# A change to a kernel

A Trainium2 kernel in raw Bass. Each change is traced through the code before it is run; then its result is given, and at the end why.

## The inputs

From the reference program:

~~~python
kernel_name = 'mk_gnn_resnorm_d1_gnn_r32_e8a216'
_drawn_inputs = setup_inputs
def setup_inputs(seed: int=0):
    np.random.seed(seed)
    _w = jnp.asarray
    def _rec_inputs():
        import jax
        import jax.numpy as jnp
        _gk = jax.random.key(seed)
        x = -0.0005121 + 1.001 * jax.random.normal(jax.random.fold_in(_gk, 1), (3125, 64), jnp.float32)
        _s = jax.random.randint(jax.random.fold_in(_gk, 2), (25000,), 0, 3125, jnp.int32)
        _d = jax.random.randint(jax.random.fold_in(_gk, 3), (25000,), 0, 3125, jnp.int32)
        _loop = jnp.arange(3125, dtype=jnp.int32)
        src = jnp.concatenate([_s, _d, _loop])
        dst = jnp.concatenate([_d, _s, _loop])
        _o = jnp.argsort(dst, stable=True)
        src = src[_o]
        dst = dst[_o]
        edge_weight1 = jax.random.uniform(jax.random.fold_in(_gk, 12), (53125, 1), jnp.float32, 0.0, 0.999999)
        return (x, src, dst, edge_weight1)
    x, src, dst, edge_weight1 = _rec_inputs()
    def _L0_gnn_setup():
        import jax, jax.numpy as jnp
        import numpy as np
        N_NODES = 50000
        N_EDGES = 25000
        NODE_NF = 64
        HIDDEN_NF = 128
        def _linear_params(key, fan_in, fan_out):
            kw, kb = jax.random.split(key)
            bound = 1.0 / np.sqrt(fan_in)
            W = jax.random.uniform(kw, (fan_in, fan_out), minval=-bound, maxval=bound, dtype=jnp.float32)
            b = jax.random.uniform(kb, (fan_out,), minval=-bound, maxval=bound, dtype=jnp.float32)
            return (W, b)
        key = jax.random.key(seed)
        ks = jax.random.split(key, 8)
        h = jax.random.normal(ks[0], (N_NODES, NODE_NF), dtype=jnp.float32)
        row = jax.random.randint(ks[1], (N_EDGES,), 0, N_NODES)
        col = jax.random.randint(ks[2], (N_EDGES,), 0, N_NODES)
        dist = jax.random.uniform(ks[3], (N_EDGES, 1), dtype=jnp.float32)
        eW1, eb1 = _linear_params(ks[4], 2 * NODE_NF + 1, HIDDEN_NF)
        eW2, eb2 = _linear_params(ks[5], HIDDEN_NF, HIDDEN_NF)
        nW1, nb1 = _linear_params(ks[6], HIDDEN_NF + NODE_NF, HIDDEN_NF)
        nW2, nb2 = _linear_params(ks[7], HIDDEN_NF, NODE_NF)
        return {'h': h, 'row': row, 'col': col, 'dist': dist, 'eW1': eW1, 'eb1': eb1, 'eW2': eW2, 'eb2': eb2, 'nW1': nW1, 'nb1': nb1, 'nW2': nW2, 'nb2': nb2}
    _L0_gnn_all = _L0_gnn_setup()
    _L0_gnn_in = {k: v for k, v in _L0_gnn_all.items() if k in ('eW1', 'eb1', 'eW2', 'eb2', 'nW1', 'nb1', 'nW2', 'nb2')}
    del _L0_gnn_all
    return {'x': x, 'src': src, 'dst': dst, 'edge_weight1': edge_weight1, 'L0_gnn_eW1': _L0_gnn_in['eW1'], 'L0_gnn_eb1': _L0_gnn_in['eb1'], 'L0_gnn_eW2': _L0_gnn_in['eW2'], 'L0_gnn_eb2': _L0_gnn_in['eb2'], 'L0_gnn_nW1': _L0_gnn_in['nW1'], 'L0_gnn_nb1': _L0_gnn_in['nb1'], 'L0_gnn_nW2': _L0_gnn_in['nW2'], 'L0_gnn_nb2': _L0_gnn_in['nb2']}
def setup_inputs(seed=0):
    import zlib
    import numpy as np
    out = dict(_drawn_inputs(seed))
    spreads = {}
    factors = {'edge_weight1': 39.441, 'L0_gnn_nb1': 4.257}
    for name, (base, spread) in spreads.items():
        noise = np.random.default_rng([zlib.crc32(name.encode()), seed]).standard_normal(out[name].shape)
        drawn = base * np.exp(spread * noise) if base else spread * noise
        out[name] = jnp.asarray(drawn.astype(out[name].dtype))
    for name, factor in factors.items():
        out[name] = (out[name] * factor).astype(out[name].dtype)
    return out
~~~

## The kernel

This version passes the check below. Parts that the changes do not touch are left out, as marked.

~~~python
from contextlib import ExitStack
import concourse.bass as bass
from concourse import mybir
F32 = mybir.dt.float32
BF16 = mybir.dt.bfloat16
I32 = mybir.dt.int32
ALU = mybir.AluOpType
ACT = mybir.ActivationFunctionType
AX = mybir.AxisListType
ENG = mybir.EngineType
NODES, NF, HID = 3125, 64, 128
EDGES = 53125
LO = 125
WIN = NODES // LO
EP = 125
ECOL = EDGES // EP
SLOT = 128
GT = 4
SPLITS = 3
EPS = 1e-5
ROUND = 1.5 * 2.0 ** 23
LOAD = [50, 30, 38, 44, 48, 54, 54, 54, 53]
CHUNKS = len(LOAD)
COL0 = [sum(LOAD[:k]) for k in range(CHUNKS)]
EVEN = [n + n % 2 for n in LOAD]
# ... lines 26 to 37 left out
V = 4
# ... lines 39 to 42 left out
HOT_RING = 5
SORTS = 3
# ... lines 45 to 50 left out
def chunk_of(g):
    for k in range(CHUNKS):
        if GT * (g + 1) <= SURE[k]:
            return k
    return CHUNKS - 1
def batches(k):
    return [(a, min(BATCH, LOAD[k] - a)) for a in range(0, LOAD[k], BATCH)]
MATCH, SCAN, TOTAL, OFFSET, SUM, SLOTS, DEST, WINDOW, SORT, READ, CARRY, CLOSE, ENCODE, NODE_X, RESIDUAL, CARRIED = (
# ... lines 59 to 70 left out
def plan():
# ... lines 72 to 78 left out
    at(TENSOR, 4, (DEST, 2, 0))
    at(VECTOR, 5, (SUM, 2, 1), (DEST, 2, 0), (SLOTS, 2, 0))
    at(TENSOR, 5, (WINDOW, 2, 0))
    at(TENSOR, 6, (CARRY, 2, 0))
    at(VECTOR, 6, (WINDOW, 2, 0))
# ... lines 84 to 86 left out
    at(TENSOR, 9, (OFFSET, 3, 0))
    at(VECTOR, 10, (OFFSET, 3, 0), (SUM, 3, 0))
    at(TENSOR, 10, (DEST, 3, 0))
    at(VECTOR, 11, (DEST, 3, 0), (SUM, 3, 1))
    at(TENSOR, 11, (WINDOW, 3, 0))
    at(VECTOR, 12, (WINDOW, 3, 0), (SLOTS, 3, 0))
# ... lines 93 to 97 left out
    at(TENSOR, 18, (OFFSET, 4, 0))
    at(VECTOR, 19, (OFFSET, 4, 0), (SUM, 4, 0))
    at(TENSOR, 19, (DEST, 4, 0))
    at(VECTOR, 20, (DEST, 4, 0), (SUM, 4, 1))
    at(TENSOR, 20, (WINDOW, 4, 0))
    at(VECTOR, 21, (SLOTS, 4, 0), (WINDOW, 4, 0))
# ... lines 104 to 107 left out
    for k in range(5, CHUNKS):
# ... lines 109 to 112 left out
        at(TENSOR, r - 14, (OFFSET, k, 0))
        at(VECTOR, r - 13, (OFFSET, k, 0))
        at(VECTOR, r - 12, (SUM, k, 0))
        at(TENSOR, r - 12, (DEST, k, 0))
        at(VECTOR, r - 11, (DEST, k, 0), (SUM, k, 1))
        at(VECTOR, r - 10, (SLOTS, k, 0))
        at(TENSOR, r - 10, (WINDOW, k, 0))
        at(VECTOR, r - 9, (WINDOW, k, 0))
# ... lines 121 to 129 left out
assert all((READ, k, 0) in sum((VECTOR.get(s, []) for s in range(SURE[k - 1] // GT - 3)), []) for k in range(1, CHUNKS))
CODED = {0: (0, COL0[1]), 1: (COL0[1], COL0[2]), 2: (COL0[2], ECOL)}
CODED_STEP = {4: 2}
CARRY_AT = {s + 1: k for s, parts in TENSOR.items() for name, k, i in parts if name == CARRY}
SORT_STEP = [-1] * len(batches(0)) + [s for s in sorted(TENSOR) for name, k, i in TENSOR[s] if name == SORT]
SIGNALLED = [n for n, s in enumerate(SORT_STEP) if s < 0 or n + SORTS < len(HOT_STEP) and HOT_STEP[n + SORTS] < s + 2]
BAT0 = [sum(len(batches(j)) for j in range(k)) for k in range(CHUNKS)]
FLUSH_GROUP = FLUSH // GT
TIGHT = FLUSH_GROUP - 4
SPANS = [(max(0, GT * n - FLUSH % GT), GT * n + GT - FLUSH % GT) for n in range(TILES // GT - FLUSH_GROUP)]
# ... lines 140 to 153 stand in the diff
ACT_SQUARES = (1, 3)
SUMMED = (2, 4, 1, 3, 5)
ROWS = [(0, 112), (112, LO)]
def build(nc, x, src, dst, edge_weight, eW1, eb1, eW2, eb2, nW1, nb1, nW2, nb2, out):
    with ExitStack() as ctx:
# ... lines 159 to 164 left out
        q_table = nc.dram_tensor("q_table", [NODES, HID], F32).ap()
        iota_i = sb("iota_i", [128, 512], I32)
        part_i = sb("part_i", [128, 1], I32)
        dest_i = sb("dest_i", [1, V, WIN], I32)
# ... lines 169 to 172 left out
        dest_c = sb("dest_c", [1, V, WIN])
# ... lines 174 to 177 left out
        minus_b = sb("minus_b", [128, 128], BF16)
        before = sb("before", [128, 128])
        ones = sb("ones", [128, 128])
        w1_sb = sb("w1_sb", [2 * NF, 2, 2, HID])
        eb1_sb = sb("eb1_sb", [HID, 1])
        w2_sb = sb("w2_sb", [HID, HID])
        wc_row = sb("wc_row", [1, HID])
        wc_part = sb("wc_part", [SPLITS, SPLITS, HID], BF16)
        b2_sb = sb("b2_sb", [128, HID])
        n1x_sb = sb("n1x_sb", [2 * NF, 2, HID])
        n1a_sb = sb("n1a_sb", [HID, HID])
        nb1_sb = sb("nb1_sb", [HID, 1])
        n2_sb = sb("n2_sb", [HID, NF])
        nb2_sb = sb("nb2_sb", [LO, NF])
        x_sb = sb("x_sb", [LO, WIN * NF])
        xT = sb("xT", [2 * NF, len(PAIRS), LO])
        q_in_sb = sb("q_in_sb", [128, WIN * HID])
        q_sb = q_in_sb[0:LO, :].rearrange("p (b f) -> p b f", b=WIN)
        hx = q_in_sb[:, 0:NODES]
        p_table = sb("p_table", [128, WIN, SPLITS, HID], BF16)
        agg = [sb(f"agg{i}", [HID, NODES]) for i in range(2)]
        src_i = sb("src_i", [EP, ECOL], I32)
        dst_i = sb("dst_i", [EP, ECOL], I32)
        w_in = sb("w_in", [EP, ECOL])
        node_f = sb("node_f", [EP, ECOL])
        lo_f = sb("lo_f", [EP, ECOL])
        lo_t = sb("lo_t", [EP, ECOL])
        win_b = sb("win_b", [EP, ECOL + 1], BF16)
        enc_i = sb("enc_i", [EP, V - 1, ECOL], I32)
        enc_t = sb("enc_t", [EP, 2, ECOL], I32)
        load = sb("load", [EP, ECOL, V, 2], BF16)
# ... lines 209 to 238 left out
        p_at = sb("p_at", [1, TABLE], I32)
# ... lines 240 to 255 left out
        turn_ps = ps("turn_ps", [128, 512])
# ... lines 257 to 281 left out
        nb2_c = const_ps[0:LO, 408:408 + NF]
        mean_c = const_ps[0:LO, 472:472 + WIN]
        def load_c(c):
            return const_ps[0:EP, 192:192 + V * c]
        hid_banks = [flat_ps[0], flat_ps[1]] * 3 + [flat_ps[0]]
        work_ps = layer_ps + [seg_ps]
        names = ("src_in src_rest_in dst_in w_landed x_in w1_in wc_row_in w2_in nodes_in iotas_ready fills_ready zeros_ready "
                 "v_done ident_ready consts_ready b2_in bias_ready agg_clear work_ready work_read wc_in "
                 "wc_ps_ready wc_copied q_stored enc_ready rest_coded rest_step load_ready "
                 "totals_ready offsets_ready dest_ready dests_ready upto_ready window_ready window_read rest_ready restT_ready "
                 "to_ready hots_ready sort_mm sorted_ready index_ready sort_read w_split w_full w_parted "
                 "hot_ready w_placed hotT_ps_ready hotT_ready hot32_ready step_ready pre_ready h1_ready e_ready e2_ready seg_ready "
                 "agg_added agg_whole hx_ps_ready hx_ready x_centred hid_ps_ready hid_summed hid_ready y_ready y_read ln_var ln_squared ln_squares ln_sd ln_done ln_inverse ln_first out_stored").split()
        (src_in, src_rest_in, dst_in, w_landed, x_in, w1_in, wc_row_in, w2_in, nodes_in, iotas_ready, fills_ready, zeros_ready,
         v_done, ident_ready, consts_ready, b2_in, bias_ready, agg_clear, work_ready, work_read, wc_in,
         wc_ps_ready, wc_copied, q_stored, enc_ready, rest_coded, rest_step, load_ready,
         totals_ready, offsets_ready, dest_ready, dests_ready, upto_ready, window_ready, window_read, rest_ready, restT_ready,
         to_ready, hots_ready, sort_mm, sorted_ready, index_ready, sort_read, w_split, w_full, w_parted,
         hot_ready, w_placed, hotT_ps_ready, hotT_ready, hot32_ready, step_ready, pre_ready, h1_ready, e_ready, e2_ready, seg_ready,
# ... lines 301 to 303 left out
        HOTS = [2 if k < MERGED else 1 + V for k in range(CHUNKS) for _ in batches(k)]
        FILLS = 6
        def first_done(m):
            return (step_ready, m + 1) if m <= TIGHT else (pre_ready, m - TIGHT)
        def second_done(m):
            return (step_ready, m + 3) if m < TIGHT - 1 else (e_ready, m - TIGHT + 2)
        def seg_done(m):
            return (step_ready, m + 5) if m < TIGHT - 3 else (seg_ready, m - TIGHT + 4)
        def turn_done(g):
            return (hotT_ps_ready, g + 1) if g < 2 else (step_ready, g - 1) if g - 2 <= TIGHT else (hotT_ps_ready, g - TIGHT)
# ... lines 314 to 322 left out
        def _(sp):
            def load_nodes(c0, c1, landed):
                for a, b in ROWS:
                    sp.dma_start(src_i[a:b, c0:c1], src.rearrange("(p t) -> p t", p=EP)[a:b, c0:c1]).then_inc(landed, 16)
            load_nodes(*CODED[0], src_in)
            for a, b in ROWS:
                sp.dma_start(w_in[a:b, :], edge_weight.rearrange("(p t) o -> p (t o)", p=EP)[a:b, :]).then_inc(w_landed, 16)
            for a, b in ROWS:
                sp.dma_start(dst_i[a:b, :], dst.rearrange("(p t) -> p t", p=EP)[a:b, :]).then_inc(dst_in, 16)
            load_nodes(COL0[1], ECOL, src_rest_in)
            sp.dma_start(eb1_sb[:], eb1.rearrange("(f a) -> f a", a=1)).then_inc(w2_in, 16)
            sp.dma_start(wc_row[:], eW1[2 * NF:2 * NF + 1, :]).then_inc(wc_row_in, 16)
            sp.dma_start(w2_sb[:], eW2).then_inc(w2_in, 16)
            sp.dma_start(b2_sb[:], eb2.rearrange("(a f) -> a f", a=1).to_broadcast([128, HID])).then_inc(b2_in, 16)
            for e in range(2):
                sp.dma_start(n1x_sb[NF * e:NF * e + NF, e, :], nW1[0:NF, :]).then_inc(nodes_in, 16)
            sp.dma_start(n1a_sb[:], nW1[NF:NF + HID, :]).then_inc(nodes_in, 16)
            sp.dma_start(nb1_sb[:], nb1.rearrange("(f a) -> f a", a=1)).then_inc(nodes_in, 16)
            sp.dma_start(n2_sb[:], nW2).then_inc(nodes_in, 16)
# ... lines 342 to 348 stand in the diff
            sp.wait_ge(wc_copied, SPLITS)
            sp.dma_start(p_table[LO:128].rearrange("p b s f -> p b (s f)"),
                         wc_part[:].rearrange("p s f -> p (s f)").unsqueeze(1).to_broadcast([SPLITS, WIN, SPLITS * HID])) \
                .then_inc(wc_in, 16)
            for i, (b0, b1) in enumerate(LAST_SPLIT):
                sp.wait_ge(*((ln_done, i) if i else (ln_first, 1)))
                for a, b in ROWS:
                    sp.dma_start(out.rearrange("(p b) f -> p b f", b=WIN)[a:b, b0:b1, :],
                                 yc[a:b, b0:b1, :]).then_inc(out_stored, 16)
            sp.wait_ge(out_stored, 32 * len(LAST_SPLIT))
        @block.scalar
        def _(act):
            A = nc.scalar
            for a, b in ROWS:
                act.dma_start(x_sb[a:b, :], x.rearrange("(p b) f -> p (b f)", b=WIN)[a:b, :]).then_inc(x_in, 16)
            for e in range(2):
                act.dma_start(w1_sb[NF * e:NF * e + NF, :, e, :],
                              eW1[0:2 * NF, :].rearrange("(q p) f -> p q f", q=2)).then_inc(w1_in, 16)
            def clear(t):
                A.activation(t[:], ones[:, 0:1].to_broadcast([HID, NODES]), ACT.Copy, scale=0.0).then_inc(agg_clear, 1)
            act.wait_ge(fills_ready, 1)
            clear(agg[0])
            def twice(values):
                return values.unsqueeze(2).to_broadcast([EP, values.shape[1], 2])
            def high(t, a, b):
                return t[:, a:b].bitcast(BF16).rearrange("p (c e) -> p c e", e=2)[:, :, 1]
            def load_twice(v, a, b):
                t = w_in if v == 0 else enc_i[:, v - 1, :]
                A.activation(load[:, a:b, v, :], twice(high(t, a, b)), ACT.Copy).then_inc(load_ready, 1)
            def load_coded(k):
                act.wait_ge(enc_ready, k + 1)
                for v in range(1, V):
                    load_twice(v, *CODED[k])
            def split_weights(k):
                n, c = FULL[k], COLS[k]
                bank = sort_ps[k % 2]
                act.wait_ge(sort_read, k + 1)
                where = [(starts(k) if k else 0, n, slice(0, n))]
                if k == CHUNKS - 1:
                    where.append((FLUSH, WIN, slice(n, c)))
                parts = [bank[:, 0, :], w_rest[:, 1, :], w_rest[:, 2, :]]
                for s in range(SPLITS):
                    if s == 1:
                        act.wait_ge(w_split, k + 1)
                    for t0, size, cols in where:
                        if cols.start:
                            last.then_inc(w_full, 1)
                            act.wait_ge(w_full, s + 1)
                        last = A.activation(table(w_parts, t0, size, SPLITS)[:, :, s], parts[s][:, cols], ACT.Copy)
                    if s == 0 and k < CHUNKS - 1:
                        A.activation(rest[:], bank[:, :, n:n + WIN], ACT.Copy).then_inc(rest_ready, 1)
                last.then_inc(w_parted, 1)
            def starts(k):
                return nc.values_load_multi_w_load_instructions(
                    queue_i[0:1, k:k + 1], engines=(ENG.Activation,), min_val=0, max_val=EP * COL0[k] // SLOT,
                    skip_runtime_bounds_check_because="no more full tiles than edges / 128")[1][0]
            for n, (q0, q1) in enumerate(PAIR_SPANS):
                act.wait_ge(work_ready, n + 1)
                r = 2 * NF if 2 * q1 <= WIN else NF
# ... lines 408 to 442 stand in the diff
                if g == 0 or chunk_of(g) != chunk_of(g - 1):
                    act.wait_ge(w_parted, chunk_of(g) + 1)
                A.activation(hot[:, g % HOT_RING, :, LO:128], w_parts[:, GT * g:GT * g + GT, :], ACT.Copy).then_inc(w_placed, 1)
            def convert(g):
                if g >= 4:
                    act.wait_ge(*seg_done(g - 4))
                A.activation(hot32[:, g % 4], hot[:, g % HOT_RING, :, 0:LO], ACT.Copy).then_inc(hot32_ready, 1)
            def turned(g):
# ... lines 451 to 453 left out
                if g in CARRY_AT:
                    A.activation(restT[:], restT_ps, ACT.Copy).then_inc(restT_ready, 1)
                A.activation(hotT[:, g % TURNED, :], hotT_ps, ACT.Copy).then_inc(hotT_ready, 1)
            def silu1(m):
# ... lines 458 to 460 left out
                A.activation(h1[:, m % 2, :], pre_of(m)[:], ACT.Silu, bias=eb1_sb[:, 0:1]).then_inc(h1_ready, 1)
            def silu2(m):
# ... lines 463 to 465 left out
                A.activation(e2[:, m % 2, :], e_of(m)[:], ACT.Silu).then_inc(e2_ready, 1)
            def node_x(n):
# ... lines 468 to 470 left out
                A.activation(hx[:, b0 * LO:b1 * LO], hid_banks[n][:, 0:(b1 - b0) * LO], ACT.Copy).then_inc(hx_ready, 1)
            def hidden(n):
# ... lines 473 to 478 left out
                A.activation(hT[:, n % 4, 0:(b1 - b0) * LO] if n else hT_first[:], hid_sb[:, n % 2, 0:(b1 - b0) * LO], ACT.Silu,
                             bias=nb1_sb[:, 0:1]).then_inc(hid_ready, 1)
            def first_squares():
                act.wait_ge(y_read, 1)
                for b in range(*OUT_SPANS[0]):
                    act.wait_ge(ln_var, b)
                    A.activation(square[:], yc[:, b, :], ACT.Square, accum_out=stat[:, 1, b:b + 1]).then_inc(ln_var, 1)
            def squares(i):
                b0, b1 = OUT_SPANS[i]
                act.wait_ge(y_read, i + 1)
                A.activation(squared[:, 1 + ACT_SQUARES.index(i), 0:b1 - b0, :], yc[:, b0:b1, :], ACT.Square).then_inc(ln_squared, 1)
            def deviation(i):
                b0, b1 = LAST_SPLIT[i]
                act.wait_ge(ln_var, OUT_SPANS[0][1])
                act.wait_ge(ln_squares, max(SUMMED.index(j) for j in SUMMED if OUT_SPANS[j][1] <= b1) + 1)
                A.activation(stat[:, 2, b0:b1], stat[:, 1, b0:b1], ACT.Sqrt, bias=eps_sb[:, 0:1],
                             scale=1.0 / NF).then_inc(ln_sd, 1)
            def put_bias(m):
                act.wait_ge(h1_ready, m + 1 if m <= TIGHT else m)
                A.activation(e_of(m)[:].rearrange("p (j f) -> p j f", j=GT), b2_sb[:].unsqueeze(1).to_broadcast([128, GT, HID]),
                             ACT.Copy).then_inc(bias_ready, 1)
            act.wait_ge(b2_in, 16)
            place_weights(0)
            turned(0)
# ... lines 503 to 508 stand in the diff
                    if m == TIGHT + 1:
                        act.wait_ge(e2_ready, m)
                        put_bias(m)
                elif m >= 2:
                    silu2(m - 2)
                for name, k, i in VECTOR.get(m - 1, ()):
                    if name == READ:
                        split_weights(k)
# ... lines 517 to 532 left out
                if m in CODED_STEP:
                    load_coded(CODED_STEP[m])
# ... lines 535 to 548 left out
            act.wait_ge(fills_ready, FILLS)
            A.activation(root[:], eps_sb[:], ACT.Sqrt)
# ... lines 551 to 555 left out
        def _(pool):
# ... lines 557 to 559 left out
            P.iota(dest_i[:], pattern=[[128, V], [1, WIN]], base=0, channel_multiplier=0).then_inc(iotas_ready, 1)
            fills = [(ones[:], 1.0), (run_prev[:], 0.0), (carried[:], 0.0), (win_b[:, ECOL:ECOL + 1], -1.0),
                     (queue_f[:], 0.0), (eps_sb[:], EPS)]
            zeros = [(w1_sb[NF:2 * NF, :, 0, :], 0.0), (w1_sb[0:NF, :, 1, :], 0.0), (xT[NF:2 * NF, len(PAIRS) - 1, :], 0.0),
                     (n1x_sb[NF:2 * NF, 0, :], 0.0), (n1x_sb[0:NF, 1, :], 0.0)]
            P.memset(fills[0][0], 1.0).then_inc(fills_ready, 1)
            pool.wait_ge(fills_ready, 1)
            for n, (t, value) in enumerate(zeros):
# ... lines 568 to 570 left out
            for n, (t, value) in enumerate(fills):
                if n:
                    pool.wait_ge(fills_ready, n)
                    P.memset(t, value).then_inc(fills_ready, 1)
            a, b = COL0[1], ECOL
# ... lines 576 to 583 left out
            P.tensor_scalar(lo_t[:, a:b], lo_f[:, a:b], -float(WIN), None, ALU.mult).then_inc(rest_step, 1)
            P.tensor_scalar(enc_t[:, 1, a:b], lo_f[:, a:b], float(1 << 20), float(TAG + (1 << 20)), ALU.mult, ALU.add)                 .then_inc(rest_coded, 1)
            pool.wait_ge(rest_step, 4)
            P.tensor_tensor(win_b[:, a:b], lo_t[:, a:b], node_f[:, a:b], ALU.add).then_inc(rest_coded, 1)
            pool.wait_ge(q_stored, 64)
# ... lines 589 to 594 stand in the diff
                    P.indirect_dma_start(
                        q_rows[:, g % RING, j, :], None, q_table,
                        bass.IndirectOffsetOnAxis(ap=q_index[:, GT * g + j:GT * g + j + 1], axis=0)
                    ).then_inc(rows_in[g % RING], 16)
            b0, b1 = LAST_SPLIT[0]
            pool.wait_ge(ln_inverse, 1)
            P.tensor_tensor(yc[:, b0:b1, :], yc[:, b0:b1, :],
                            stat[:, 0, b0:b1].unsqueeze(2).to_broadcast([LO, b1 - b0, NF]), ALU.mult).then_inc(ln_first, 1)
        @block.tensor
        def _(pe):
            def mm(o, lhsT, rhs, start, stop, **kw):
                return nc.tensor.matmul(o, lhsT, rhs, start=start, stop=stop, **kw)
            def sort(k, i):
                c, n = COLS[k], BAT0[k] + i
                a, m = batches(k)[i]
                if i == 0 and k:
                    pe.wait_ge(window_read, k + 1)
                pe.wait_ge(hots_ready, sum(HOTS[:n + 1]))
                for b in range(m):
                    last = mm(sort_ps[k % 2][:, :, 0:c], row_hot[:, n % SORTS, b, :], load_hot[:, n % SORTS, b, :, 0:c],
                              a + b == 0, k == 0 and a + b == LOAD[k] - 1)
                if n in SIGNALLED:
                    last.then_inc(sort_mm, 1)
            def part(name, k, i):
                if name == OFFSET:
                    pe.wait_ge(totals_ready, k + 1)
                    mm(earlier_ps[k % 2], before[0:EP, 0:EP], total[:], True, True)
                    mm(all_ps[k % 2], ones[0:EP, 0:EP], total[:], True, True).then_inc(offsets_ready, 1)
                elif name == DEST:
                    pe.wait_ge(dest_ready, k + 1)
                    last = mm(upto_ps[bank_of(k)], tiles_upto[0:1, :], ones[0:1, 0:1], True, True)
                    if k:
                        last = mm(dest_ps[k % 2], dest_row[:].rearrange("p v b -> p (v b)"), ones[0:1, 0:1], True, True)
                    last.then_inc(dests_ready, 1)
                elif name == WINDOW:
                    pe.wait_ge(upto_ready, k + 1)
                    mm(window_ps[bank_of(k)][:, 0:FULL[k]], ones[0:WIN - 1, 0:1], ge[0:WIN - 1, 0:FULL[k]], True, True) \
                        .then_inc(window_ready, 1)
                elif name == SORT:
                    sort(k, i)
                elif name == CLOSE:
                    pe.wait_ge(to_ready, k)
                    pe.wait_ge(restT_ready, k)
                    mm(sort_ps[k % 2][:, :, 0:COLS[k]], restT[:], dest_hot[:, :, 0:COLS[k]], False, True) \
                        .then_inc(sorted_ready, 1)
                elif name == NODE_X:
                    node_x(k)
            pe.wait_ge(x_in, 32)
            pe.wait_ge(ident_ready, 1)
            for n, (q0, q1) in enumerate(PAIR_SPANS):
                for q in range(q0, q1):
                    b0, b1 = PAIRS[q]
                    last = nc.tensor.transpose(work_ps[n % 4][0:(b1 - b0) * NF, (q - q0) * LO:(q - q0 + 1) * LO],
                                               x_sb[:, b0 * NF:b1 * NF], ident_f[0:LO, 0:LO])
# ... lines 649 to 693 stand in the diff
                    pe.wait_ge(hotT_ready, g)
                for j in range(GT):
                    last = nc.tensor.transpose(hotT_ps[:, j * 128:(j + 1) * 128], hot[:, g % HOT_RING, j, :], ident_b[:])
                if g in CARRY_AT:
                    pe.wait_ge(rest_ready, CARRY_AT[g])
                    last = nc.tensor.transpose(restT_ps, rest[:].rearrange("p v b -> p (v b)"), ident_b[:])
                return last
            p_flat = p_table[:].rearrange("p b s f -> p (b s f)")
# ... lines 702 to 707 stand in the diff
                pe.wait_ge(rows_in[m % RING], 16 * GT * (m // RING + 1))
                pe.wait_ge(hotT_ready, m + 1)
                if m >= LAYERS:
                    pe.wait_ge(e2_ready, m - 2 if m <= TIGHT + 1 else m - 1)
                for j in range(GT):
                    o = pre_of(m)[:, j * 128:(j + 1) * 128]
                    mm(o, q_rows[:, m % RING, j, :], ident_f[:], j == 0, False, is_transpose=True, skip_group_check=True)
                    for s in range(SPLITS):
                        last = mm(o, p_flat[:, bass.ds(windows[j] + s * HID, HID)],
                                  hotT[:, m % TURNED, j * 128:(j + 1) * 128], False, s == SPLITS - 1, skip_group_check=True)
                return last
            def second_layer(m):
                pe.wait_ge(h1_ready, m + 1)
                pe.wait_ge(bias_ready, m + 1)
                for j in range(GT):
                    last = mm(e_of(m)[:, j * HID:(j + 1) * HID], h1[:, m % 2, j * 128:(j + 1) * 128], w2_sb[:],
                              False, True, skip_group_check=True)
                return last
            def segment(m):
# ... lines 727 to 730 left out
                for j in range(GT):
                    last = mm(seg_ps[:, j * LO:(j + 1) * LO], e2[:, m % 2, j * HID:(j + 1) * HID],
                              hot32[:, m % 4, j, :], True, True)
                return last
            def x_part(n):
# ... lines 736 to 738 left out
                for first in firsts:
                    q0, q1 = first // 2, (b1 - 1 - first) // 2 + first // 2 + 1
                    last = mm(out[:, first - b0:b1 - b0:2, :], n1x_sb[:, first % 2, :], xT[:, q0:q1, :],
                              first == firsts[0], first == firsts[-1])
                return last
            def node_x(n):
                pe.wait_ge(w_parted, CHUNKS)
# ... lines 746 to 750 left out
            def hidden(n):
# ... lines 752 to 758 left out
                mm(hid_banks[n][:, 0:(b1 - b0) * LO], n1a_sb[:], agg[0][:, b0 * LO:b1 * LO], True, True) \
                    .then_inc(hid_ps_ready, 1)
            def node_out(i):
# ... lines 762 to 766 left out
                    pe.wait_ge(hotT_ready, GROUPS)
                if i >= 4:
                    pe.wait_ge(y_read, i - 2)
                for b in range(b0, b1):
                    at = b - SPANS[n][0]
# ... lines 772 to 788 stand in the diff
            turn(0).then_inc(hotT_ps_ready, 1)
            turn(1).then_inc(hotT_ps_ready, 1)
            for m in range(GROUPS):
                if 2 <= m <= TIGHT:
                    second_layer(m - 2)
# ... lines 794 to 796 left out
                if m + 2 < GROUPS:
                    last = turn(m + 2)
                    if m > TIGHT:
                        last.then_inc(hotT_ps_ready, 1)
                if 4 <= m <= TIGHT:
# ... lines 802 to 807 stand in the diff
                if m == TIGHT:
                    segment(m - 3).then_inc(seg_ready, 1)
                    second_layer(m - 1).then_inc(e_ready, 1)
                    segment(m - 2).then_inc(seg_ready, 1)
                    second_layer(m).then_inc(e_ready, 1)
# ... lines 813 to 830 left out
        def _(dve):
# ... lines 832 to 839 left out
            def then(ins):
                done(mark(ins))
# ... lines 842 to 854 left out
            D.tensor_scalar(minus_b[:], ident_f[:], -1.0, None, ALU.mult).then_inc(consts_ready, 1)
# ... lines 856 to 873 left out
            def part(name, k, i):
# ... lines 875 to 877 left out
                n, m, c0 = LOAD[k], EVEN[k], COL0[k]
# ... lines 879 to 896 left out
                elif name == TOTAL:
                    done(scanned[k, 2])
                    mark(D.tensor_copy(run_end[:], count3[:, :, m - 1]))
                    for a, b in WSPLIT:
                        last = mark(D.tensor_copy(run_prev[:, a + 1:b], count3[:, a:b - 1, m - 1]))
# ... lines 902 to 904 left out
                elif name == OFFSET:
                    dve.wait_ge(offsets_ready, k + 1)
# ... lines 907 to 957 left out
                elif name == DEST:
# ... lines 959 to 964 left out
                    if k:
                        D.tensor_scalar(dest_hot[:, :, 0:COLS[k]],
                                        iota_f[0:V * WIN, :].rearrange("p (v c) -> p v c", v=V)[:, :, 0:COLS[k]],
                                        dest_col[:, 0:1], None, ALU.is_equal).then_inc(to_ready, 1)
                elif name == WINDOW:
                    dve.wait_ge(window_ready, k + 1)
                    t0 = queue(k)
                    where = slice(0, FULL[k]) if k == 0 else bass.ds(t0, FULL[k])
                    mark(D.tensor_scalar(p_at[0:1, where], window_ps[bank_of(k)][:, 0:FULL[k]], float(SPLITS * HID), None, ALU.mult))
                    D.tensor_scalar(agg_at[0:1, where], window_ps[bank_of(k)][:, 0:FULL[k]], float(LO), None,
                                    ALU.mult).then_inc(window_read, 1)
                    dve.wait_ge(window_read, k + 1)
                    if k == CHUNKS - 1:
                        mark(D.tensor_scalar(p_at[0:1, FLUSH:TILES], iota_f[0:1, 0:WIN], float(SPLITS * HID), None, ALU.mult))
                        then(D.tensor_scalar(agg_at[0:1, FLUSH:TILES], iota_f[0:1, 0:WIN], float(LO), None, ALU.mult))
                elif name == SORT:
                    sort(k, i)
                elif name == READ:
                    read_sorted(k)
                elif name == ENCODE:
                    encode(*CODED[k])
            def residual(i):
                wide = [LO, WIN, NF]
                if i == 0:
# ... lines 989 to 992 left out
                    then(D.scalar_tensor_tensor(n2_sb[:], n2_sum[:].to_broadcast([HID, NF]), -1.0 / NF, n2_sb[:], ALU.mult, ALU.add))
# ... lines 994 to 997 left out
                else:
                    D.scalar_tensor_tensor(yc, mean_c.unsqueeze(2).to_broadcast(wide), -1.0 / NF, yc,
                                           ALU.mult, ALU.add).then_inc(x_centred, 1)
            starts = {}
            def queue(k):
                if k and k not in starts:
                    starts[k] = nc.values_load_multi_w_load_instructions(
                        queue_i[0:1, k:k + 1], engines=(ENG.DVE,), min_val=0, max_val=EP * COL0[k] // SLOT,
# ... lines 1006 to 1009 left out
            def sort(k, i):
                c, n = COLS[k], BAT0[k] + i
                a, m = batches(k)[i]
                q, c0 = n % SORTS, COL0[k] + a
                if n >= SORTS:
                    if n - SORTS in SIGNALLED:
                        dve.wait_ge(sort_mm, SIGNALLED.index(n - SORTS) + 1)
# ... lines 1017 to 1030 stand in the diff
                def each(t, width):
                    return t.unsqueeze(2).to_broadcast([EP, m, width // 2, 2])
                made = mark(D.tensor_tensor(pairs(col_hot[:, q, 0:m, 0:c]), iota(c), each(col2[:, a:a + m, :], c), ALU.is_equal))
                D.tensor_tensor(pairs(row_hot[:, q, 0:m, :]), iota(SLOT), each(row2[:, a:a + m, :], SLOT),
                                ALU.is_equal).then_inc(hots_ready, 1)
                done(made)
                if k < MERGED:
                    wide = [EP, m, V, c // 2, 2]
                    D.tensor_tensor(load_hot[:, q, 0:m, :, 0:c].rearrange("p m v (a b) -> p m v a b", b=2),
                                    pairs(col_hot[:, q, 0:m, 0:c]).unsqueeze(2).to_broadcast(wide),
                                    values.unsqueeze(3).to_broadcast(wide), ALU.mult).then_inc(hots_ready, 1)
                    return
                for v in range(V):
                    D.tensor_tensor(pairs(load_hot[:, q, 0:m, v, 0:c]), pairs(col_hot[:, q, 0:m, 0:c]),
                                    each(values[:, :, v, :], c), ALU.mult).then_inc(hots_ready, 1)
            def read_sorted(k):
                n, c = FULL[k], COLS[k]
                bank = sort_ps[k % 2]
                bits = [bank[:, v, 0:c].bitcast(I32) for v in range(V)]
                where = [(queue(k), n, slice(0, n))]
                if k == CHUNKS - 1:
# ... lines 1052 to 1054 left out
                if k == 0:
                    dve.wait_ge(sort_mm, len(batches(0)))
# ... lines 1057 to 1059 left out
                if k == CHUNKS - 1:
# ... lines 1061 to 1125 left out
            def add_out(i):
# ... lines 1127 to 1131 left out
                D.tensor_tensor(yc[:, b0:b1, :], yc[:, b0:b1, :],
                                y_banks[i][0:LO, 0:w * NF].rearrange("p (b f) -> p b f", b=w), ALU.add).then_inc(y_read, 1)
# ... lines 1134 to 1137 left out
            def sum_squares(i):
                b0, b1 = OUT_SPANS[i]
                if i in ACT_SQUARES:
                    dve.wait_ge(ln_squared, ACT_SQUARES.index(i) + 1)
                at = squared[:, 1 + ACT_SQUARES.index(i) if i in ACT_SQUARES else 0, 0:b1 - b0, :]
                D.tensor_reduce(stat[:, 1, b0:b1], at, AX.X, ALU.add).then_inc(ln_squares, 1)
                dve.wait_ge(ln_squares, SUMMED.index(i) + 1)
# ... lines 1145 to 1148 left out
            def scale(i):
                b0, b1 = LAST_SPLIT[i]
                dve.wait_ge(ln_inverse, i + 1)
                D.tensor_tensor(yc[:, b0:b1, :], yc[:, b0:b1, :],
                                stat[:, 0, b0:b1].unsqueeze(2).to_broadcast([LO, b1 - b0, NF]), ALU.mult).then_inc(ln_done, 1)
            dve.wait_ge(fills_ready, FILLS)
# ... lines 1155 to 1239 left out
~~~

## The check

Each version is built for the chip and then run in the instruction-level simulator with its race detector on. The run must end, and the outputs must be finite and agree with the reference within bounds. A version can fail by a data race, a semaphore race, a deadlock, NaN or inf, wrong values, a read of memory that it has not written, or a refusal by the build. The simulator fills memory that was never written with NaN and refuses most reads of bytes that still belong to an earlier tile.

## Change 1, to the kernel above

~~~diff
--- before.py
+++ after.py
@@ -140,14 +140,18 @@
 assert SPANS[-1][1] == WIN
 PAIRS = [(b, min(b + 2, WIN)) for b in range(0, WIN, 2)]
 PAIR_SPANS = [(a, min(a + 4, len(PAIRS))) for a in range(0, len(PAIRS), 4)]
-PARTS = [(s, b, min(b + 4, WIN)) for s in range(1, SPLITS) for b in range(0, WIN, 4)]
 USE_PQ = len(PAIR_SPANS)
-USE_PARTS = USE_PQ + len(PAIRS)
-USES = USE_PARTS + len(PARTS)
-def part_use(s, b1):
-    if s == 0:
-        return USE_PQ + (b1 + 1) // 2 - 1
-    return USE_PARTS + PARTS.index((s, (b1 - 1) // 4 * 4, b1))
+PQ_SLOTS = len(PAIRS) + SPLITS - 1
+def slot_uses():
+    uses, n = {}, USE_PQ
+    for i in range(PQ_SLOTS):
+        for s in range(SPLITS):
+            if 0 <= i - s < len(PAIRS):
+                uses[i - s, s] = n
+                n += 1
+    return uses, n
+PART_USE, USES = slot_uses()
+WC_SLOT = PQ_SLOTS - SPLITS - 2
 OUT_SPANS = [(0, SPANS[1][1])] + SPANS[2:]
 OUTS = len(OUT_SPANS)
 LAST_SPLIT = [(0, 13), (13, 21), (21, WIN)]
@@ -342,7 +346,7 @@
             sp.dma_start(nb2_sb[:], nb2.rearrange("(a f) -> a f", a=1).to_broadcast([LO, NF])).then_inc(nodes_in, 16)
             q_rows_out = q_table.rearrange("(p b) f -> p b f", b=WIN)
             for n0, n1 in ((0, 7), (7, len(PAIRS))):
-                sp.wait_ge(work_read, USE_PQ + n1)
+                sp.wait_ge(work_read, PART_USE[n1 - 1, 0] + 1)
                 b0, b1 = PAIRS[n0][0], PAIRS[n1 - 1][1]
                 for a, b in ROWS:
                     sp.dma_start(q_rows_out[a:b, b0:b1, :], q_sb[a:b, b0:b1, :]).then_inc(q_stored, 16)
@@ -408,35 +412,30 @@
                 A.activation(xT[0:r, q0:q1, :],
                              work_ps[n % 4][0:r, 0:(q1 - q0) * LO].rearrange("p (b l) -> p b l", b=q1 - q0),
                              ACT.Copy).then_inc(work_read, 1)
-            for q, (b0, b1) in enumerate(PAIRS):
+            def copy_pair(q, s):
+                b0, b1 = PAIRS[q]
                 n = b1 - b0
-                act.wait_ge(work_ready, USE_PQ + q + 1)
+                act.wait_ge(work_ready, PART_USE[q, s] + 1)
                 both = work_ps[(USE_PQ + q) % 4][0:LO, 0:2 * n * HID].rearrange("p (q b f) -> p q b f", q=2, b=n)
-                A.activation(p_table[0:LO, b0:b1, 0, :], both[:, 0], ACT.Copy)
-                A.activation(q_sb[:, b0:b1, :], both[:, 1], ACT.Copy).then_inc(work_read, 1)
-                if q == 2:
+                last = A.activation(p_table[0:LO, b0:b1, s, :], both[:, 0], ACT.Copy)
+                if s == 0:
+                    last = A.activation(q_sb[:, b0:b1, :], both[:, 1], ACT.Copy)
+                last.then_inc(work_read, 1)
+            for i in range(PQ_SLOTS):
+                for s in range(SPLITS):
+                    if 0 <= i - s < len(PAIRS):
+                        copy_pair(i - s, s)
+                if i == 2:
                     act.wait_ge(w_landed, 32)
-                    load_twice(0, 0, ECOL)
-                if q == 6:
+                    load_twice(0, *CODED[0])
+                if i == 4:
                     load_coded(0)
-            def copy_part(i):
-                s, b0, b1 = PARTS[i]
-                act.wait_ge(work_ready, USE_PARTS + i + 1)
-                A.activation(p_table[0:LO, b0:b1, s, :],
-                             work_ps[(USE_PARTS + i) % 4][0:LO, 0:(b1 - b0) * HID].rearrange("p (b f) -> p b f", b=b1 - b0),
-                             ACT.Copy).then_inc(work_read, 1)
-            for s in range(SPLITS):
-                if s:
-                    copy_part(s - 1)
-                act.wait_ge(wc_ps_ready, s + 1)
-                A.activation(wc_part[:, s, :], turn_ps[0:SPLITS, 0:HID], ACT.Copy).then_inc(wc_copied, 1)
+                if i >= WC_SLOT and i - WC_SLOT < SPLITS:
+                    act.wait_ge(wc_ps_ready, i - WC_SLOT + 1)
+                    A.activation(wc_part[:, i - WC_SLOT, :], turn_ps[0:SPLITS, 0:HID], ACT.Copy).then_inc(wc_copied, 1)
             clear(agg[1])
-            for i in range(2, len(PARTS)):
-                copy_part(i)
-                if i == 4:
-                    split_weights(0)
-                if i == 9:
-                    load_coded(1)
+            load_twice(0, COL0[1], ECOL)
+            split_weights(0)
             act.wait_ge(w2_in, 32)
             def place_weights(g):
                 act.wait_ge(hot_ready, g + 1)
@@ -503,6 +502,7 @@
             place_weights(1)
             turned(1)
             place_weights(2)
+            load_coded(1)
             for m in range(GROUPS):
                 if m > TIGHT:
                     silu2(m - 1)
@@ -589,6 +589,13 @@
             for g in range(GROUPS):
                 if g == 0 or chunk_of(g) != chunk_of(g - 1):
                     pool.wait_ge(index_ready, chunk_of(g) + 1)
+                if g == 1:
+                    pool.wait_ge(window_ready, 1)
+                if g == 2:
+                    pool.wait_ge(offsets_ready, 2)
+                if g == 3:
+                    pool.wait_ge(step_ready, 1)
+                    pool.wait_ge(window_ready, 2)
                 if g >= RING:
                     pool.wait_ge(*first_done(g - RING))
                 for j in range(GT):
@@ -649,45 +656,39 @@
                 last.then_inc(work_ready, 1)
             pe.wait_ge(w1_in, 32)
             pe.wait_ge(zeros_ready, 3)
-            for q, (b0, b1) in enumerate(PAIRS):
+            def pq(q):
+                b0, b1 = PAIRS[q]
                 n = b1 - b0
-                pe.wait_ge(work_read, max(q // 4, USE_PQ + q - 4) + 1)
+                pe.wait_ge(work_read, (PART_USE[q - 4, SPLITS - 1] if q >= 4 else q) + 1)
                 mm(work_ps[(USE_PQ + q) % 4][0:LO, 0:2 * n * HID].rearrange("p (q b f) -> p q b f", q=2, b=n),
-                   xT[0:n * NF, q, :], w1_sb[0:n * NF, :, 0:n, :], True, True).then_inc(work_ready, 1)
-                if q == 0:
-                    pe.wait_ge(consts_ready, 1)
-                    pe.wait_ge(fills_ready, FILLS)
-                    part(OFFSET, 0, 0)
-            def p_part(i):
-                s, b0, b1 = PARTS[i]
-                u = USE_PARTS + i
-                o = work_ps[u % 4][0:LO, 0:(b1 - b0) * HID]
-                pe.wait_ge(work_read, max(u - 4, part_use(s - 1, b1)) + 1)
-                for b in range(b0, b1, 2):
-                    n = min(2, b1 - b)
-                    mm(o[:, (b - b0) * HID:(b - b0 + n) * HID], xT[0:n * NF, b // 2, :],
-                       w1_sb[0:n * NF, 0, 0:n, :].rearrange("p b f -> p (b f)"), b == b0, False)
-                for t in range(s):
-                    last = mm(o, minus_b[0:LO, 0:LO], p_table[0:LO, b0:b1, t, :], False, t == s - 1)
-                last.then_inc(work_ready, 1)
-            parts = iter(range(len(PARTS)))
-            def p_parts(n):
-                for _ in range(n):
-                    p_part(next(parts))
-            pe.wait_ge(wc_row_in, 16)
-            for s in range(SPLITS):
-                if s:
-                    p_parts(1)
-                    pe.wait_ge(wc_copied, s)
+                   xT[0:n * NF, q, :], w1_sb[0:n * NF, :, 0:n, :], True, False, skip_group_check=True).then_inc(work_ready, 1)
+            def less(q, s):
+                b0, b1 = PAIRS[q]
+                pe.wait_ge(work_read, PART_USE[q, s - 1] + 1)
+                mm(work_ps[(USE_PQ + q) % 4][0:LO, 0:(b1 - b0) * HID], minus_b[0:LO, 0:LO], p_table[0:LO, b0:b1, s - 1, :],
+                   False, s == SPLITS - 1, skip_group_check=True).then_inc(work_ready, 1)
+            def row_split(s):
+                pe.wait_ge(wc_copied, s) if s else pe.wait_ge(wc_row_in, 16)
                 last = mm(turn_ps[0:SPLITS, 0:HID], ones[0:1, 0:SPLITS], wc_row[:], True, s == 0)
                 for t in range(s):
                     last = mm(turn_ps[0:SPLITS, 0:HID], minus_b[0:SPLITS, 0:SPLITS], wc_part[:, t, :], False, t == s - 1)
                 last.then_inc(wc_ps_ready, 1)
-                sort(0, s)
-            for i in range(SPLITS, len(batches(0))):
+            for i in range(PQ_SLOTS):
+                if i < len(PAIRS):
+                    pq(i)
+                for s in range(1, SPLITS):
+                    if 0 <= i - s < len(PAIRS):
+                        less(i - s, s)
+                if i == 0:
+                    pe.wait_ge(consts_ready, 1)
+                    pe.wait_ge(fills_ready, FILLS)
+                    part(OFFSET, 0, 0)
+                if i >= WC_SLOT and i - WC_SLOT < SPLITS:
+                    row_split(i - WC_SLOT)
+                if i >= WC_SLOT:
+                    sort(0, i - WC_SLOT)
+            for i in range(PQ_SLOTS - WC_SLOT, len(batches(0))):
                 sort(0, i)
-                if i in (3, 5, 7):
-                    p_parts(1)
             def turn(g):
                 pe.wait_ge(w_placed, g + 1)
                 if g >= 1:
@@ -702,6 +703,7 @@
             def first_layer(m):
                 if m == 0 or chunk_of(m) != chunk_of(m - 1):
                     pe.wait_ge(w_split, chunk_of(m) + 1)
+                    pe.wait_ge(window_read, chunk_of(m) + 1)
                 windows = nc.values_load_multi_w_load_instructions(
                     p_at[0:1, GT * m:GT * m + GT], engines=(ENG.PE,), min_val=0, max_val=(WIN - 1) * SPLITS * HID,
                     skip_runtime_bounds_check_because="a window's number is a count of 24 comparisons")[1]
@@ -772,17 +774,8 @@
                     h = hT_first[:] if at < 0 else hT[:, n % 4, at * LO:(at + 1) * LO]
                     last = mm(y_banks[i][0:LO, (b - b0) * NF:(b - b0 + 1) * NF], h, n2_sb[:], True, True)
                 last.then_inc(y_ready, 1)
-            p_parts(1)
             part(DEST, 0, 0)
-            p_parts(1)
             part(WINDOW, 0, 0)
-            p_parts(2)
-            part(OFFSET, 1, 0)
-            p_parts(1)
-            part(DEST, 1, 0)
-            p_parts(1)
-            part(WINDOW, 1, 0)
-            p_parts(3)
             pe.wait_ge(work_read, USES)
             pe.wait_ge(wc_in, 16)
             pe.wait_ge(w2_in, 32)
@@ -802,6 +795,10 @@
                     last = segment(m - 4)
                 if m <= TIGHT:
                     last.then_inc(step_ready, 1)
+                if m == 0:
+                    part(OFFSET, 1, 0)
+                    part(DEST, 1, 0)
+                    part(WINDOW, 1, 0)
                 for name, k, i in TENSOR.get(m, ()):
                     if name != CARRY:
                         part(name, k, i)
@@ -1017,14 +1014,11 @@
                     else:
                         dve.wait_ge(step_ready, SORT_STEP[n - SORTS] + 2)
                 if i == 0:
-                    dve.wait_ge(load_ready, 1 + (V - 1) * (min(k, 2) + 1))
+                    dve.wait_ge(load_ready, V + 1 + (V - 1) * min(k, 2) if k else V)
                     if k:
                         dve.wait_ge(hots_ready, sum(HOTS[:n]))
-                        then(D.tensor_copy(load_c(LOAD[k]), load[:, c0:c0 + LOAD[k], :, :].rearrange("p c v e -> p (c v e)").bitcast(F32)))
-                if k:
-                    values = load_c(LOAD[k])[:, V * a:V * (a + m)].bitcast(BF16).rearrange("p (m v e) -> p m v e", m=m, v=V)
-                else:
-                    values = load[:, c0:c0 + m, :, :]
+                    then(D.tensor_copy(load_c(LOAD[k]), load[:, COL0[k]:COL0[k + 1] if k + 1 < CHUNKS else ECOL, :, :].rearrange("p c v e -> p (c v e)").bitcast(F32)))
+                values = load_c(LOAD[k])[:, V * a:V * (a + m)].bitcast(BF16).rearrange("p (m v e) -> p m v e", m=m, v=V)
                 def iota(width):
                     return iota0_c[:, 0:width].rearrange("p (a b) -> p a b", b=2).unsqueeze(1) \
                         .to_broadcast([EP, m, width // 2, 2])
~~~

### Trace

1. Hunks in order.
 - Constants: `PARTS` and `part_use` go. `slot_uses`, `PART_USE`, `USES` and `WC_SLOT` come.
 - SP: the `q_stored` DMAs wait on `PART_USE[n1 - 1, 0] + 1`.
 - ACT: `copy_pair(q, s)` replaces the two copy loops. `load_twice(0, ...)` is split in two. `split_weights(0)` moves, and `load_coded(1)` goes after `place_weights(2)`.
 - Pool: waits at g = 1, 2, 3 on `window_ready`, `offsets_ready` and `step_ready`.
 - PE: `pq`, `less` and `row_split` over `work_ps` and `turn_ps`. OFFSET/DEST/WINDOW of chunk 1 move to m == 0. `first_layer` waits on `window_read`.
 - DVE `sort`: new `load_ready` counts, and chunk 0 values now pass through `load_c` in `const_ps`.

2. Numbers. WIN = 25 gives 13 pairs, the last being (24, 25). `PAIR_SPANS` has 4 entries, so USE_PQ = 4 and PQ_SLOTS = 15. Uses: slot 0 (0,0)=4; slot 1 (1,0)=5, (0,1)=6; slot 2 (2,0)=7, (1,1)=8, (0,2)=9; slot 12 (12,0)=37, (11,1)=38, (10,2)=39; slot 13 (12,1)=40, (11,2)=41; slot 14 (12,2)=42. USES = 43 and WC_SLOT = 10.

3. Does the increment order match the numbering? PE issues `pq(i)`, `less(i-1,1)`, `less(i-2,2)`, each with one `work_ready`. ACT loops s = 0, 1, 2 over `copy_pair(i - s, s)`, each with one `work_read`. Both follow `slot_uses`. Four transposes and four xT copies precede them, so both totals are 43, which `pe.wait_ge(work_read, USES)` meets.

4. Bank reuse. `pq(q)` writes bank q % 4.
 - q = 0 waits for 1, so the xT copy of bank 0 is done; q = 3 waits for 4.
 - q = 4 waits `PART_USE[0,2] + 1` = 10, so the last reader of bank 0 is done and xT for pairs 4..7 has landed.
 - q = 12 waits for (8,2), number 33, to be read; ACT does that in slot 10. No read is still open when the bank is cleared.

5. Accumulation. `pq` starts the bank with start True and 512 columns (256 for the last pair). `less(q,1)` subtracts part 0 from the left half, and `less(q,2)` then subtracts part 1. The PSUM page of the Trainium skill says a matmul without `first_mm` adds where the bit is set, and only TensorE changes bits; ACT's reads between leave them. No other printed start hits that bank before pq(q+4). The residue P - p0 - p1 is what the old code formed, so values hold. The right half is read only with s == 0.

6. Can ACT read the bank while `less` writes it? `less(q,1)` waits `PART_USE[q,0] + 1`, carried by the later of ACT's two copies, the `q_sb` one. The p_table copy sits ahead of it on ACT, whose queue the skill's PSUM page calls strict FIFO. `less(q,2)` waits for the single s = 1 copy. ACT waits on `work_ready` before each read. Closed both ways.

7. Operands. `minus_b[0:LO, 0:LO]` and p_table are both bf16, output 125 by 256 fp32 in one bank. `consts_ready` and `fills_ready` are awaited in slot 0, before the first `less` in slot 1 and the first `ones` use in slot 10. Zero blocks are covered by `zeros_ready` 3 for the w1 halves and the last xT.

8. `row_split` in slots 10, 11, 12. PE split s waits `wc_copied` s; ACT copies at the same slot with `wc_ps_ready` s + 1. In slot 10 PE also runs `sort(0,0)`, needing DVE hots, which need `load_ready` 4. ACT gives that at slot 4, before it needs anything of slot 10. ACT at slot 4 waits `enc_ready` 1; PE passed OFFSET 0 in slot 0, and the old wait at q == 6 likewise came ahead of every sort. No cycle appears in the printed lines. `sort(0, ...)` gets 0..4 in slots, then 5 upward: each batch once.

9. SP: PART_USE[6,0] = 19 gives 20; PART_USE[12,0] gives 38. Every q_sb copy of pairs 0..6, then 0..12, has a number at or below those, so the stored rows are written. `q_stored` still totals 64.

10. `load_ready`: 1 for `load_twice(0, *CODED[0])`, 4 after `load_coded(0)`, 5 after the rest of weight, 8 after `load_coded(1)`, 11 after `load_coded(2)`. DVE waits V = 4, then 5 + 3 = 8, then 11. Each count implies the slices read; one engine increments it in order.

11. Chunk 0 through `load_c`. Slice 0:50 is 400 bf16, 200 fp32, matching V * 50, columns 192..392 of `const_ps`, below 408 where `nb2_c` starts. The write is fp32, legal in PSUM, and `then` awaits it. The multiply has one PSUM input (`values`) and one SBUF (`col_hot`), within the rule of one PSUM tensor input. The view has the same [m, V, 2] shape as before. Whether another engine touches that bank in the prologue is in left-out lines; printed names show only DVE constants there.

12. Does moving `load_coded(1)` stall DVE? DVE needs 8 at chunk 1's first hots; ACT now gets there only after `place_weights(2)`, which waits for three `hot_ready`. That is safe if DVE makes hots 0..2 before sorting chunk 1. DVE's prologue is left out (1155-1239), so this stays open.

13. The chunk 1 parts now follow `first_layer(0)` and `turn(2)`. PE needs `w_placed` 3 first, so DVE must not block on `offsets_ready` 2 before its third hot. Same unseen lines. `first_layer` gains `window_read` chunk + 1: for chunk 0 it replaces the order the earlier `upto_ready` 2 would give, since p_at of WINDOW 0 is written ahead of the increment on DVE. For chunk 1, WINDOW 1 is issued in m = 0, well before chunk 1's first group.

14. Pool: g = 1 waits `window_ready` 1, issued before the step loop. g = 2 waits `offsets_ready` 2, after `first_layer(0)`, which needs only ring slot 0. g = 3 waits `step_ready` 1 and `window_ready` 2, both in iteration 0. PE needs rows 1, 2, 3 only in iterations 1, 2, 3. No cycle with PE.

15. PE tail: `part(DEST,0,0)` and WINDOW follow all of chunk 0's sorts, and `turn(0)` still follows `wc_in`, so `turn_ps` is free. `split_weights(0)` waits `sort_read` 1, which follows sorts that precede nothing ACT still owes.

16. Weighing. The printed counts, banks and values all agree. The riskiest new access is `less(q, s)` writing a bank ACT reads, closed by `pe.wait_ge(work_read, PART_USE[q, s - 1] + 1)`; for p_at it is the new `window_read` wait. What remains is a possible deadlock from DVE's unseen prologue order (steps 12, 13). The forecast is a pass, with deadlock the likeliest alternative.

Verdict before the run: it passes the check (chance of passing: 73 in 100).

### Result

The version passed the check. It also gave the right result on a Trainium2 chip.

## Why change 1 passed

A near version failed with a data race:

~~~text
RaceCondition: Single-core race (core 0)
READ(p_at) without proper synchronization with prior op WRITE(p_at) which is DVE instruction #105, but this READ is only synchronized with DVE instructions through #103.
Prior Instruction I-16865 : DVE TensorScalarPtr wait:S[window_ready]>=1 out=[dt.int32@p_at_set:[[512, 1], [1, 49]]] in=[dt.float32@sort_ps1_set+128:[[512, 1], [1, 49]], 384] op0=AluOpType.mult reverse0=False op1=AluOpType.bypass reverse1=False apply_transpose=False is_tensor_scalar_addr=False is_scalar_tensor_tensor=False is_tensor_tensor_scan=False negate_second_output=False  update:S[v_done]++1
[cut]
~~~

From that version to this one:

~~~diff
--- before.py
+++ after.py
@@ -704,4 +704,5 @@
                 if m == 0 or chunk_of(m) != chunk_of(m - 1):
                     pe.wait_ge(w_split, chunk_of(m) + 1)
+                    pe.wait_ge(window_read, chunk_of(m) + 1)
                 windows = nc.values_load_multi_w_load_instructions(
                     p_at[0:1, GT * m:GT * m + GT], engines=(ENG.PE,), min_val=0, max_val=(WIN - 1) * SPLITS * HID,
~~~

The easiest break is the read of `p_at` in `first_layer(0)`. Before the change, PE ran `part(OFFSET, 1, 0)`, `part(DEST, 1, 0)` and `part(WINDOW, 1, 0)` ahead of the step loop. Their waits on DVE, such as `upto_ready` 2, likely put PE past DVE's WINDOW 0 writes; the DVE order is left out. The change moves those parts to `if m == 0:`, after `first_layer(0)`, and so loses that order.

The near version shows it. DVE #105 writes 49 words of `p_at` from `window_ps` and updates only `v_done`, while PE's read is ordered only through #103. `w_split` therefore does not cover the write.

The added `pe.wait_ge(window_read, chunk_of(m) + 1)` does. `window_read` is raised by the `agg_at` write, the next DVE instruction after the `p_at` write in WINDOW. The deciding rule is the message's: a read must be synchronized with the prior write. The PSUM page adds that VectorE's queue is strict FIFO.

The recycled `work_ps` banks also hold: each `less` waits for ACT's copy of the preceding part, and `pq(q)` waits for the last copy of pair q - 4. This version passed in the simulator and gave the right result on a chip.

The trace in hindsight. The forecast was right. Step 13 decided it: it found that `window_read` replaces the order that the earlier `upto_ready` 2 would give, which is the line that the near version lacks.

Step 7 is false at "before the first `ones` use in slot 10": `part(OFFSET, 0, 0)` already uses `ones[0:EP, 0:EP]` in slot 0, after the same waits. Step 3 is loose at "Four transposes": PE issues 13 transposes, one for each pair, in four groups with one `work_ready` each, so its total of 43 stands.

Steps 11, 12 and 13 rested on left-out lines: other users of the `const_ps` bank, DVE's prologue order, and the third `hot_ready`. The result settles the deadlock doubt of steps 12 and 13, since the run ended, and shows no race on that bank. Uses 4 to 42, `USES` = 43, the SP waits 20 and 38, and `load_ready` 4, 8 and 11 recount correctly.

To carry over. When a producer-side stage such as chunk 1's OFFSET, DEST and WINDOW is moved later on one engine, list which later reads relied on its waits for order, and give each such read a wait on a semaphore raised by the write that it needs or by a later compute instruction of the engine that made the write.
